# A change to a kernel

A Trainium2 kernel in raw Bass. Each change is traced through the code before it is run; then its result is given, and at the end why.

## The inputs

From the reference program:

~~~python
kernel_name = 'mk_adaln_d1_jaxref_r4_3e44fa'
_drawn_inputs = setup_inputs
def setup_inputs(seed: int=0):
    np.random.seed(seed)
    _w = jnp.asarray
    def _L0_attn_setup():
        import jax, jax.numpy as jnp
        import numpy as np
        DIM = 256
        HEADS = 16
        HEAD_DIM = DIM // HEADS
        ROPE_BASE = 500000.0
        SCALE = HEAD_DIM ** (-0.5)
        def _rope_cos_sin(T, dtype=jnp.float32):
            inv_freq = 1.0 / ROPE_BASE ** (jnp.arange(0, HEAD_DIM, 2, dtype=jnp.float32) / HEAD_DIM)
            t = jnp.arange(T, dtype=jnp.float32)
            freqs = t[:, None] * inv_freq[None, :]
            emb = jnp.concatenate([freqs, freqs], axis=-1)
            return (jnp.cos(emb).astype(dtype), jnp.sin(emb).astype(dtype))
        def _rotate_half(x):
            x1, x2 = jnp.split(x, 2, axis=-1)
            return jnp.concatenate([-x2, x1], axis=-1)
        def _apply_rope(x, cos, sin):
            return x * cos + _rotate_half(x) * sin
        key = jax.random.key(seed)
        k1, k2, k3 = jax.random.split(key, 3)
        B, T = (4, 1024)
        x = jax.random.normal(k1, (B, T, DIM), dtype=jnp.float32)
        W_qkv = jax.random.normal(k2, (DIM, 3 * DIM), dtype=jnp.float32) * DIM ** (-0.5)
        W_out = jax.random.normal(k3, (DIM, DIM), dtype=jnp.float32) * DIM ** (-0.5)
        return {'x': x, 'W_qkv': W_qkv, 'W_out': W_out}
    _L0_attn_in = _L0_attn_setup()
    def _L0_ffn_setup():
        import jax, jax.numpy as jnp
        import numpy as np
        E = 8
        K = 2
        CF = 1.25
        key = jax.random.key(seed)
        kx, kr, kg, ku, kd = jax.random.split(key, 5)
        D, F = (256, 1024)
        x = jax.random.normal(kx, (4, 512, D), dtype=jnp.float32)
        router_w = 0.02 * jax.random.normal(kr, (E, D), dtype=jnp.float32)
        wg = jax.random.normal(kg, (E, D, F), dtype=jnp.float32) / np.sqrt(D)
        wu = jax.random.normal(ku, (E, D, F), dtype=jnp.float32) / np.sqrt(D)
        wd = jax.random.normal(kd, (E, F, D), dtype=jnp.float32) / np.sqrt(F)
        return {'x': x, 'router_w': router_w, 'wg': wg, 'wu': wu, 'wd': wd}
    _L0_ffn_in = _L0_ffn_setup()
    _L0_c = _w((lambda *s: np.random.randn(*s).astype(np.float32) * 0.05)(2, 256))
    _L0_wmod = _w((lambda *s: np.random.randn(*s).astype(np.float32) * 0.05)(256, 6 * 256) * 256 ** (-0.5))
    _d = {'L0_attn_x': _L0_attn_in['x'], 'L0_attn_W_qkv': _L0_attn_in['W_qkv'], 'L0_attn_W_out': _L0_attn_in['W_out'], 'L0_ffn_router_w': _L0_ffn_in['router_w'], 'L0_ffn_wg': _L0_ffn_in['wg'], 'L0_ffn_wu': _L0_ffn_in['wu'], 'L0_ffn_wd': _L0_ffn_in['wd'], 'L0_c': _L0_c, 'L0_wmod': _L0_wmod}
    _x0 = _d['L0_attn_x']
    _d['L0_attn_x'] = jax.random.normal(jax.random.fold_in(jax.random.key(seed), 1), (2, 2048, 256), dtype=_x0.dtype)
    del _x0
    return _d
def setup_inputs(seed=0):
    import zlib
    import numpy as np
    out = dict(_drawn_inputs(seed))
    spreads = {}
    factors = {'L0_attn_W_qkv': 7.195, 'L0_attn_W_out': 6.558}
    for name, (base, spread) in spreads.items():
        noise = np.random.default_rng([zlib.crc32(name.encode()), seed]).standard_normal(out[name].shape)
        drawn = base * np.exp(spread * noise) if base else spread * noise
        out[name] = jnp.asarray(drawn.astype(out[name].dtype))
    for name, factor in factors.items():
        out[name] = (out[name] * factor).astype(out[name].dtype)
    return out
~~~

## The kernel

This version passes the check below. Parts that the changes do not touch are left out, as marked.

~~~python
from contextlib import ExitStack
import concourse.bass as bass
# ... lines 3 to 9 stand in the diff
AXY = mybir.AxisListType.XY
B, T, D = 2, 2048, 256
H, HD = 16, 16
HALF = HD // 2
N = B * T
NT = N // P
TB = NT // B
KC = D // P
HC = H // KC
E, TOPK, F = 8, 2, 1024
# ... lines 20 to 30 left out
LAG = TB + 2
GATE_STEP = 5
Q_SCALE = float(HD) ** -0.5
# ... lines 34 to 40 stand in the diff
NV = 2
# ... lines 42 to 47 left out
class Step:
    def __init__(self, k, j, rep):
        self.k, self.j, self.rep = k, j, rep
    def t(self, off):
        return self.k * 2 + (self.j + off)
    def par(self, off):
        return (self.j + off) % 2
    def half(self, off):
        return self.k + (self.j + off) // 2
def wait(eng, sem, value):
    if isinstance(value, int) and value <= 0:
        return
    assert isinstance(value, int) or bass.sinput_min_value(value) > 0
    eng.wait_ge(sem, value)
# ... lines 62 to 64 left out
def steps(eng, emit, segments):
    for lo, hi, looped in segments:
# ... lines 67 to 69 left out
                emit(Step(k, 1, lo + 1))
# ... lines 71 to 80 stand in the diff
    r = s.rep
    u = r - LAG
# ... lines 83 to 89 stand in the diff
    out_t = out_rows.rearrange("(n p) d -> n p d", p=P)
# ... lines 91 to 96 left out
    with ExitStack() as ctx:
        def sb(name, shape, dt=F32):
            return ctx.enter_context(nc.sbuf_tensor(name, shape, dt))
        def sem(name):
            return ctx.enter_context(nc.semaphore(name))
        bank = [ctx.enter_context(nc.psum_tensor(f"bank{i}", [P, 512], F32)) for i in range(8)]
        const_sb = sb("const_sb", [P, 3 * P + HC + E])
        ident = const_sb[:, 0:P]
# ... lines 105 to 112 left out
        before, zeros_b = sb("before", [P, P], BF16), sb("zeros_b", [P, P], BF16)
        ones_b = sb("ones_b", [P, P], BF16)
        ones_f = sb("ones_f", [P, P])
# ... lines 116 to 118 left out
        routerT = sb("routerT", [P, KC, E])
# ... lines 120 to 123 left out
        mod_row = sb("mod_row", [B, 4, D])
# ... lines 125 to 128 left out
        half_neg = sb("half_neg", [P, 1])
        iota_s = sb("iota_s", [P, P], BF16)
# ... lines 131 to 138 stand in the diff
        unit = sb("unit", [P, DIGITS])
# ... lines 140 to 161 left out
        def sa(name, shape, dt=F32):
            return own.enter_context(nc.sbuf_tensor(name, shape, dt))
# ... lines 164 to 176 left out
        rot = [sa(f"rot{i}", [P, 2 * D]) for i in range(2)]
        neg, feat = sa("neg", [P, 2 * D]), sa("feat", [P, 2 * D])
        vx = [sa(f"vx{i}", [P, KC, P + 1]) for i in range(2)]
        qT = [sa(f"qT{i}", [P, D]) for i in range(2)]
        kvb = [sa(f"kvb{b}", [P, KC, P + HC]) for b in range(B)]
        q_in = [sa(f"q_in{i}", [P, D]) for i in range(2)]
# ... lines 183 to 197 stand in the diff
        side = sb("side", [P, 2 * P], BF16)
        reset = sb("reset", [P, 2 * E, NT])
# ... lines 200 to 207 left out
        hid_l = [sb(f"hid_l{i}", [P, CAP], F32R) for i in range(2)]
# ... lines 209 to 221 stand in the diff
        def kept_at(j):
# ... lines 223 to 225 left out
        ld_c, ld_mod, ld_const, ld_w = sem("ld_c"), [sem(f"ld_mod{i}") for i in range(2)], sem("ld_const"), sem("ld_w")
# ... lines 227 to 233 stand in the diff
        tr_h, hT_d, qk_done, qkv_done, neg_d = (sem(n) for n in ("tr_h", "hT_d", "qk_done", "qkv_done", "neg_d"))
        hTh_d, hTl_d = sem("hTh_d"), sem("hTl_d")
        rope_m, rope_d, v_done, exp_d, feat_d = (sem(n) for n in ("rope_m", "rope_d", "v_done", "exp_d", "feat_d"))
        tr_q, qT_d, kv_d, kvb_d, kvb_link = (sem(n) for n in ("tr_q", "qT_d", "kv_d", "kvb_d", "kvb_link"))
        o_d, dmax, drec, att_d = sem("o_d"), sem("dmax"), sem("drec"), sem("att_d")
# ... lines 239 to 245 stand in the diff
        in_d, tn_d, ri_d = sem("in_d"), sem("tn_d"), sem("ri_d")
        band_d, diag_d, place_d, spot_d = (sem(n) for n in ("band_d", "diag_d", "place_d", "spot_d"))
        facts_d, look_d, idx_d = (sem(n) for n in ("facts_d", "look_d", "idx_d"))
        raw_a, raw_b, sp_h, sp_l = (sem(n) for n in ("raw_a", "raw_b", "sp_h", "sp_l"))
# ... lines 250 to 259 left out
        def _(sp):
# ... lines 261 to 276 left out
            def step(s):
                on = stages(s)
                if on["qload"]:
                    o = 1 - LAG
                    wait(sp, o_d, s.t(o - 1))
                    wait(sp, st_q[s.par(o)], (s.half(o) + 1) * 16)
                    sp.dma_start(q_in[s.par(o)][:, :], q_store[s.t(o)]).then_inc(ld_q[s.par(o)], 16)
                if on["xrload"]:
# ... lines 285 to 298 stand in the diff
                if on["xload"] and s.rep >= -2:
# ... lines 300 to 320 left out
                if 0 <= s.rep - (LAG + 1) < WEIGHT_LOADS:
                    part = s.rep - (LAG + 1)
                    load_weights(0, 0, raw_a, parts=(part,))
                    load_weights(0, FC // 2, raw_b, parts=(part,))
            steps(sp, step, ATT)
# ... lines 326 to 332 stand in the diff
            sp.wait_ge(trx_d, XG)
# ... lines 334 to 351 left out
        def _(pool):
            nc.gpsimd.memset(ones_f[:, :], 1.0).then_inc(plink_s, 1)
            pool.wait_ge(plink_s, 1)
            nc.gpsimd.affine_select(out=ident, in_=ones_f[:, :], compare_op=ALU.is_equal, fill=0.0, base=0,
                                    pattern=[[1, P]], channel_multiplier=-1).then_inc(id_d, 1)
# ... lines 357 to 360 left out
            for i in range(2):
                nc.gpsimd.memset(vx[i][:, :, P:P + 1], 1.0).then_inc(plink_s, 1)
            pool.wait_ge(plink_s, 6)
            nc.gpsimd.affine_select(out=before[:, :], in_=zeros_b[:, :], compare_op=ALU.is_gt, fill=-1.0, base=0,
# ... lines 365 to 371 stand in the diff
            nc.gpsimd.iota(vals[:, :, 0], pattern=[[0, NT]], base=0, channel_multiplier=1,
                           allow_small_or_imprecise_dtypes=True).then_inc(plink_s, 1)
            nc.gpsimd.iota(vals[:, :, 1], pattern=[[P, NT]], base=0, channel_multiplier=0,
                           allow_small_or_imprecise_dtypes=True).then_inc(plink_s, 1)
# ... lines 376 to 384 left out
            def step(s):
# ... lines 386 to 399 left out
                if on["trh"] and spared(s):
                    wait(pool, hTh_d, s.t(2))
                    nc.gpsimd.tensor_tensor(hT_l[s.par(1)][:, :, :], hT[:, :, :], hT_h[s.par(1)][:, :, :].bitcast(F32),
                                            ALU.subtract).then_inc(hTl_d, 1)
                if on["scale2"]:
# ... lines 405 to 413 stand in the diff
                    if s.rep + o == 0:
                        pool.wait_ge(ld_all, 3 * B * 16)
                    wait(pool, norm2, s.t(o + 1))
                    wait(pool, h2_d, s.t(o))
# ... lines 418 to 424 stand in the diff
                    wait(pool, rope_m, s.t(1))
                    wait(pool, feat_d, s.t(-1))
# ... lines 427 to 437 stand in the diff
                        out=xg[par][:, a, :], out_offset=None, in_=h2_rows,
                        in_offset=bass.IndirectOffsetOnAxis(ap=g_idx[par][:, a:a + 1], axis=0))\
                        .then_inc(ga_d[next(g for g, t in enumerate(ROW_GROUPS) if a in t)], 16)
            def scatter(e, par):
                wait_apart(pool, sc_d, e * CT * 16 + 16, apart)
                for a in range(CT):
                    wait_apart(pool, ym_d, e * CT + a + 1, apart)
                    nc.gpsimd.indirect_dma_start(
                        out=out_rows, out_offset=bass.IndirectOffsetOnAxis(ap=s_idx[par][:, a:a + 1], axis=0),
# ... lines 447 to 453 stand in the diff
            gather(0, 0)
# ... lines 455 to 467 left out
        def _(act):
# ... lines 469 to 472 left out
            act.wait_ge(ld_c, 16)
# ... lines 474 to 482 stand in the diff
                if s.rep < 2:
                    act.wait_ge(plink_s, 6)
                nc.scalar.copy(vx[s.par(0)][:, :, 0:P], v_ps.rearrange("p (c n) -> p c n", c=KC)).then_inc(v_done, 1)
            def step(s):
# ... lines 487 to 492 left out
                if on["trh"]:
# ... lines 494 to 498 left out
                    for k in range(KC):
                        ins = nc.scalar.activation(hT[:, k, :], hT_ps[:, k, :], ACT.Identity,
                                                   bias=mod_col[:, 0, k, b:b + 1], scale=mod_col[:, 1, k, b:b + 1])
                    ins.then_inc(hT_d, 1)
                if on["norm"] and on["att"]:
                    wait(act, scale1, s.t(3))
                    wait(act, tr_h, s.t(2))
                    nc.scalar.activation(hn[:, :], x_in[s.par(2)][:, :], ACT.Identity, bias=sh1[:, :],
                                         scale=rs1[:, :]).then_inc(norm1, 1)
# ... lines 508 to 518 left out
                if on["feat"]:
                    wait(act, rope_d, s.t(0))
                    wait(act, feat_d, s.t(-1))
                    nc.scalar.activation(neg[:, :], rot[s.par(-1)][:, :], ACT.Relu, scale=-1.0).then_inc(neg_d, 1)
                if on["qkv"] and not on["att"]:
# ... lines 524 to 530 stand in the diff
                    wait(act, y_d, s.t(o))
# ... lines 532 to 556 stand in the diff
# ... lines 557 to 615 left out
        def _(dve):
            chain = [0]
            def link(ins):
                chain[0] += 1
                ins.then_inc(link_s, 1)
                dve.wait_ge(link_s, chain[0])
# ... lines 622 to 630 left out
            def w_low(i):
                sl = slice(i * D, (i + 1) * D)
                dve.wait_ge(act_pre, 2 + i)
                return V.tensor_tensor(wqkv_l[:, :, sl], wqkv_sb[:, :, sl], wqkv_h[:, :, sl].bitcast(F32), ALU.subtract)
            def mod_rows(part):
                g_ps = (row_ps[0][:, 0:D], row_ps[1][:, D:])
# ... lines 637 to 644 stand in the diff
                    return
                i = (part - 1) % 2
# ... lines 647 to 652 left out
                if part == 7:
                    link(V.tensor_scalar(gate_mag[:, :, :], gate_mag[:, :, :], GATE_MIN, None, ALU.max))
# ... lines 655 to 660 stand in the diff
                                mod_all[:, b, 0, :].unsqueeze(1).to_broadcast([P, KC, D]), ALU.mult).then_inc(dve_pre, 1)
# ... lines 662 to 671 left out
            def variance2(s, o):
                variance(st2, mv2, bn2, ag2, s.t(o + 1))
                wait(dve, scale2, s.t(o - 1))
                finish_stats(mv2, nm2[s.par(o)], ve2[s.par(o)], ag2, stat2, s.t(o + 1))
# ... lines 676 to 712 stand in the diff
                    dve.wait_ge(act_pre, 2)
# ... lines 714 to 754 left out
                if s.rep == -1:
                    w_low(2).then_inc(dve_pre, 1)
                if on["feat"]:
# ... lines 758 to 790 stand in the diff
                        link(RED(fold[:, :], ident.rearrange("p (q r) -> p r q", q=Q), AX, ALU.add))
                    V.tensor_copy(same_r[:, :].rearrange("p (q r) -> p q r", q=Q),
# ... lines 793 to 798 stand in the diff
                    b = s.rep // TB - 1
                    dve.wait_ge(kv_d, s.rep - 1)
                    V.tensor_tensor(kvb[b][:, :, 0:P], kv_ps[:, :, 0:P],
                                    blk[:, 0:P].unsqueeze(1).to_broadcast([P, KC, P]), ALU.mult)
# ... lines 803 to 809 stand in the diff
            V.tensor_copy(val[:, :], valI[:, :]).then_inc(val_d, 1)
            dve.wait_ge(val_d, 1)
            def count_round(n):
                limits = first_cand[:, n // HIGH, :] if n in (0, HIGH) else cand[:, :]
                for d in range(2):
                    ins = V.tensor_scalar(hit[:, d, :], val[:, :], limits[:, d:d + 1], 0.0, ALU.is_ge,
# ... lines 816 to 847 left out
            def place_masks(part):
                lo, hi = PLACES[part]
                tb = thr_b[:, lo:hi].unsqueeze(1).to_broadcast([P, NT, hi - lo])
                for k, op in enumerate((ALU.is_gt, ALU.is_equal)):
                    ins = TT(mask2[:, k, lo:hi, :].rearrange("p e n -> p n e"), wgt[:, :, lo:hi], tb, op)
# ... lines 853 to 1052 left out
        def _(pe):
            MM = nc.tensor.matmul
            TR = nc.tensor.transpose
# ... lines 1056 to 1070 left out
            def product(out, x, w, cols):
                n = 0
                for k in range(KC):
                    for j, i in ((0, 0), (0, 1), (1, 0)):
                        ins = MM(out, x[j][:, k, :], w[i][:, k, cols], start=n == 0, stop=n == 3 * KC - 1)
                        n += 1
                return ins
            def mod_rows(i):
                pe.wait_ge(ld_rest, 64)
                for k in range(KC):
                    at = 2 * D + i * 2 * D
                    last = MM(row_ps[i], cT[:, k, :], wmod_sb[:, k, at:at + 2 * D], start=k == 0, stop=k == KC - 1)
                if i == 1:
# ... lines 1084 to 1089 stand in the diff
                    wait(pe, norm1, s.t(2))
# ... lines 1091 to 1102 left out
                if on["kv"]:
                    wait(pe, feat_d, s.t(-1))
                    wait(pe, qT_d, s.t(-2))
                    if on["trh"]:
                        wait(pe, hT_d, s.t(2))
# ... lines 1108 to 1113 stand in the diff
                        pe.wait_ge(dve_pre, 5)
                    product(v_ps, (hT_h[s.par(0)], hT_l[s.par(0)]), (wqkv_h, wqkv_l), slice(2 * D, 3 * D))\
                        .then_inc(qkv_done, 1)
                if on["kv"]:
# ... lines 1118 to 1124 left out
                    for k in range(KC):
                        last = MM(kv_ps[:, k, :], feat[:, D + k * P:D + (k + 1) * P], vx[s.par(-2)][:, k, :],
                                  start=False, stop=False, skip_group_check=True)
# ... lines 1128 to 1133 stand in the diff
                    if alone(s):
                        wait(pe, oT_d, s.t(o))
                    else:
                        wait(pe, x2_d, s.t(o))
# ... lines 1138 to 1140 left out
                if on["att"]:
                    o = -LAG
                    b = (s.rep + o) // TB
                    if s.rep == LAG:
                        pe.wait_ge(dve_pre, 6)
                    if s.rep in (LAG, NT + 2):
                        pe.wait_ge(kvb_d, b + 1)
                    wait(pe, ld_q[s.par(o)], (s.half(o) + 1) * 16)
                    wait(pe, att_d, s.t(o))
                    for k in range(KC):
# ... lines 1151 to 1164 stand in the diff
                    wait(pe, oT_d, s.t(o + 1))
                    if (s.rep + o) % TB == 0:
                        pe.wait_ge(dve_pre, 7 + b)
                    if alone(s):
                        wait(pe, x2_d, s.t(o))
# ... lines 1170 to 1188 stand in the diff
            last.then_inc(r_pe, 1)
            for n in range(DIGITS):
# ... lines 1191 to 1194 left out
                MM(bank[1][:, 2:3], same_n[:, :], cnt_a[:, :], start=False, stop=False, skip_group_check=True)
# ... lines 1196 to 1204 stand in the diff
                    cols = slice(k * (hi - lo) * NT, (k + 1) * (hi - lo) * NT)
# ... lines 1206 to 1220 left out
            def transpose_x(e, par, g, first=False):
# ... lines 1222 to 1226 left out
                for k in range(KC):
                    for j, a in enumerate(tiles):
                        at = (k * len(tiles) + j) * P
                        last = TR(bank[(0, 1, 7)[g] if first else 7][:, at:at + P], xg[par][:, a, k * P:(k + 1) * P], ident[:, :])
# ... lines 1231 to 1237 stand in the diff
            def gate_up(e, par, f, first=False):
# ... lines 1239 to 1386 left out
~~~

## The check

Each version is built for the chip and then run in the instruction-level simulator with its race detector on. The run must end, and the outputs must be finite and agree with the reference within bounds. A version can fail by a data race, a semaphore race, a deadlock, NaN or inf, wrong values, a read of memory that it has not written, or a refusal by the build. The simulator fills memory that was never written with NaN and refuses most reads of bytes that still belong to an earlier tile.

## Change 1, to the kernel above

~~~diff
--- before.py
+++ after.py
@@ -3,7 +3,7 @@
 from concourse import mybir
 P = 128
 F32, F32R = mybir.dt.float32, mybir.dt.float32r
-BF16, I32 = mybir.dt.bfloat16, mybir.dt.int32
+BF16, I32, U32 = mybir.dt.bfloat16, mybir.dt.int32, mybir.dt.uint32
 ALU = mybir.AluOpType
 ACT = mybir.ActivationFunctionType
 AX = mybir.AxisListType.X
@@ -34,7 +34,8 @@
 LN_EPS, DEN_EPS, TOPW_EPS, GATE_MIN = 1e-5, 1e-6, 1e-6, 0.25
 TOP_BIT = 29
 PLACES = ((0, 1), (1, E))
-EARLY = NT - 6
+GROUPS = ((0, TB), (TB, NT - 8), (NT - 8, NT))
+CHOICE = 9
 DIGITS = (TOP_BIT + 1) // 2
 HIGH = 8
 LOW_BITS = 2 * (DIGITS - HIGH)
@@ -71,10 +72,12 @@
         else:
             for s in range(lo, hi):
                 emit(Step(s // 2, s % 2, s))
-ATT = [(-3, TB + 8, False), (TB + 8, NT - 4, True),
-       (NT - 4, NT + 6, False), (NT + 6, NT + TB, True), (NT + TB, NT + TB + 7, False)]
+ATT = [(-3, NT + TB + 7, False)]
 def spared(s):
     return 2 <= s.rep < TB
+FIRST_CHOICE = NT + 6
+SECOND_CHOICE = NT + LAG - 5
+EX_STEPS = (FIRST_CHOICE, SECOND_CHOICE)
 def alone(s):
     return s.rep >= NT + 6
 def stages(s):
@@ -83,7 +86,7 @@
     on = lambda t: 0 <= t < NT
     return dict(xload=on(r + 4), stats=on(r + 3), norm=on(r + 2), trh=on(r + 1), qkv=on(r), feat=on(r - 1), kv=on(r - 2), qstore=on(r - 3),
                 qload=on(u + 1), xrload=on(u), att=on(u), proj=on(u - 1), scale2=on(u - 2), second=on(u - 3),
-                trh2=on(u - 4), logit=on(u - 5))
+                trx2=on(u - 2), logit=on(u - 3), h2st=on(u - 4))
 def build_program(nc, x, w_qkv, w_out, router, wg, wu, wd, c, wmod, rope, consts, out):
     xt = x.rearrange("b (n p) d -> (b n) p d", p=P)
     out_rows = out.rearrange("b t d -> (b t) d")
@@ -131,8 +134,12 @@
         warm = sb("warm", [1, 1])
         ahead = sb("ahead", [1, 1])
         logits = sb("logits", [P, NT, E])
-        small = [sb(f"small{i}", [P, NT]) for i in range(8)]
-        rev = sb("rev", [P, E])
+        rs2 = sb("rs2", [P, NT])
+        col_r = sb("col_r", [P, KC, 2 * B, E])
+        router_c, router_0 = sb("router_c", [P, KC, B * E]), sb("router_0", [P, B * E])
+        ranked, place_of = sb("ranked", [P, NT, E]), sb("place_of", [P, NT, E], U32)
+        total, den, pair_w = sb("total", [P, NT]), sb("den", [P, NT]), sb("pair_w", [P, NT, 2])
+        e_id = sb("e_id", [P, E], U32)
         wgt = sb("wgt", [P, NT, E])
         cand, below = sb("cand", [P, 3]), sb("below", [P, 3])
         won, beats = sb("won", [P, 1]), sb("beats", [P, 3])
@@ -183,15 +190,16 @@
         den_m, den_r = sa("den_m", [P, KC, HC]), sa("den_r", [P, KC, HC])
         att, attT = sa("att", [P, D]), sa("attT", [P, D])
         x_re = [sa(f"x_re{i}", [P, D]) for i in range(2)]
-        x2 = [sa(f"x2_{i}", [P, D]) for i in range(2)]
+        x2 = [sa(f"x2_{i}", [P, D]) for i in range(3)]
         st2, mv2 = sa("st2", [P, 6]), sa("mv2", [P, 2])
         nm2, ve2 = ([sa(f"{n}_{i}", [P, 1]) for i in range(2)] for n in ("nm2", "ve2"))
-        rs2, sh2 = sa("rs2", [P, 1]), sa("sh2", [P, 1])
+        sh2 = sa("sh2", [P, 1])
         xn2, xm2 = [sa(f"xn2_{i}", [P, D]) for i in range(2)], sa("xm2", [P, D])
         h2 = [sa(f"h2_{i}", [P, D]) for i in range(2)]
-        h2T = sa("h2T", [P, D])
+        x2T = sa("x2T", [P, D])
         own.close()
-        big = [sb(f"big{i}", [P, NT, E]) for i in range(8)]
+        over, ex = sb("over", [P, NT, E]), sb("ex", [P, NT, E])
+        pair = sb("pair", [P, NT, 2, E])
         valI, val = sb("valI", [P, 2 * P], I32), sb("val", [P, 2 * P])
         restI, rest_v = sb("restI", [P, 2 * P], I32), sb("rest_v", [P, 2 * P])
         hit = sb("hit", [P, 2, 2 * P], BF16)
@@ -209,13 +217,16 @@
         yo = sb("yo", [P, CT, D])
         qk_ps = bank[0][:, :]
         v_ps = bank[1][:, 0:D]
-        h2T_ps = bank[6][:, 0:D]
+        x2T_ps = bank[6][:, 0:D]
+        colr_ps = bank[6][:, P:P + KC * 2 * B].rearrange("p (k j) -> p k j", k=KC)
+        sumr_ps = bank[6][:, 2 * P:2 * P + 2 * B * E]
         o_ps = bank[2][:, 0:KC * (P + HC)].rearrange("p (c n) -> p c n", c=KC)
-        lg_ps = [bank[6][:, D:D + E], bank[4][:, 0:E]]
+        def lg_ps(s, t):
+            return bank[t % 2][:, 0:E] if alone(s) else bank[1][:, D:D + E]
         kv_ps = bank[3][:, 0:KC * (P + 1)].rearrange("p (c n) -> p c n", c=KC)
         hT_ps = bank[4][:, 0:D].rearrange("p (c n) -> p c n", c=KC)
         qT_ps = bank[4][:, D:2 * D]
-        ex = bank[5][:, :]
+        exf = bank[5][:, :]
         oT_ps = [bank[7][:, 0:D], bank[5][:, 0:D]]
         y_ps = bank[7][:, D:2 * D]
         row_ps = (bank[2][0:B, :], bank[7][0:B, :])
@@ -227,7 +238,8 @@
         id_d, ld_wv, ld_blk, ld_rope = sem("id_d"), sem("ld_wv"), sem("ld_blk"), sem("ld_rope")
         ld_rest, st_mod, ld_ga, ld_all = sem("ld_rest"), sem("st_mod"), sem("ld_ga"), sem("ld_all")
         ld_x, ld_q, ld_xr = ([sem(f"{n}{i}") for i in range(2)] for n in ("ld_x", "ld_q", "ld_xr"))
-        st_q, st_x2, st_h2 = ([sem(f"{n}{i}") for i in range(2)] for n in ("st_q", "st_x2", "st_h2"))
+        st_q, st_h2 = ([sem(f"{n}{i}") for i in range(2)] for n in ("st_q", "st_h2"))
+        st_x2 = [sem(f"st_x2{i}") for i in range(3)]
         pe_pre, act_pre, dve_pre, pool_pre = sem("pe_pre"), sem("act_pre"), sem("dve_pre"), sem("pool_pre")
         link_s, plink_s = sem("link_s"), sem("plink_s")
         bn1, ag1, stat1, pow1, scale1, norm1 = (sem(n) for n in ("bn1", "ag1", "stat1", "pow1", "scale1", "norm1"))
@@ -239,7 +251,9 @@
         tr_o, oT_d, y_d, x2_d = sem("tr_o"), sem("oT_d"), sem("y_d"), sem("x2_d")
         bn2, ag2, stat2, pow2, scale2 = (sem(n) for n in ("bn2", "ag2", "stat2", "pow2", "scale2"))
         norm2, pm2, h2_d = sem("norm2"), sem("pm2"), sem("h2_d")
-        tr_h2, h2T_d, lg_d, lgc = sem("tr_h2"), sem("h2T_d"), sem("lg_d"), sem("lgc")
+        tr_x2, x2T_d, lg_d, lgc = sem("tr_x2"), sem("x2T_d"), sem("lg_d"), sem("lgc")
+        max_d, pick_d, choice_d, ex_d = sem("max_d"), sem("pick_d"), sem("choice_d"), sem("ex_d")
+        row_d, colr_d, colr_z, sumr_d, router_d = (sem(n) for n in ("row_d", "colr_d", "colr_z", "sumr_d", "router_d"))
         r_dve, r_act, r_pe = sem("r_dve"), sem("r_act"), sem("r_pe")
         cnt_d, cnta_d, tot_d, won_d, cand_d, val_d = (sem(n) for n in ("cnt_d", "cnta_d", "tot_d", "won_d", "cand_d", "val_d"))
         pre_d = sem("pre_d")
@@ -285,14 +299,15 @@
                     o = -LAG
                     wait(sp, x2_d, s.t(o - 1))
                     sp.dma_start(x_re[s.par(o)][:, :], xt[s.t(o)]).then_inc(ld_xr[s.par(o)], 16)
-                if on["trh2"]:
+                if on["h2st"]:
                     o = -LAG - 4
                     wait(sp, h2_d, s.t(o + 1))
                     sp.dma_start(h2_t[s.t(o)], h2[s.par(o)][:, :]).then_inc(st_h2[s.par(o)], 16)
                 if on["scale2"]:
                     o = -LAG - 2
                     wait(sp, x2_d, s.t(o + 1))
-                    sp.dma_start(out_t[s.t(o)], x2[s.par(o)][:, :]).then_inc(st_x2[s.par(o)], 16)
+                    t = s.t(o)
+                    sp.dma_start(out_t[t], x2[t % 3][:, :]).then_inc(st_x2[t % 3], 16)
                 if on["qstore"]:
                     wait(sp, qT_d, s.t(-2))
                     sp.dma_start(q_store[s.t(-3)], qT[s.par(-3)][:, :]).then_inc(st_q[s.par(-3)], 16)
@@ -326,7 +341,7 @@
             sp.wait_ge(ld_all, 3 * B * 16)
             for b in range(B):
                 sp.dma_start(gate_t[b], mod_all[:, b, 3, :].unsqueeze(1).to_broadcast([P, TB, D])).then_inc(st_gate, 16)
-            sp.wait_ge(r_dve, 2)
+            sp.wait_ge(r_dve, 3)
             sp.dma_start(w_t, wgt[:, :, :]).then_inc(st_w, 16)
             sp.wait_ge(sp_h, 4)
             sp.wait_ge(sp_l, 4)
@@ -365,7 +380,7 @@
                                     pattern=[[1, P]], channel_multiplier=-1).then_inc(plink_s, 1)
             nc.gpsimd.iota(iota_s[:, :], pattern=[[1, P]], base=0, channel_multiplier=0,
                            allow_small_or_imprecise_dtypes=True).then_inc(plink_s, 1)
-            nc.gpsimd.iota(rev[:, :], pattern=[[-1, E]], base=E, channel_multiplier=0,
+            nc.gpsimd.iota(e_id[:, :], pattern=[[1, E]], base=0, channel_multiplier=0,
                            allow_small_or_imprecise_dtypes=True).then_inc(plink_s, 1)
             nc.gpsimd.iota(block_id[:, :], pattern=[[1, BLOCKS]], base=0, channel_multiplier=0,
                            allow_small_or_imprecise_dtypes=True).then_inc(plink_s, 1)
@@ -405,9 +420,10 @@
                     o = -LAG - 2
                     wait(pool, stat2, s.t(o + 1))
                     wait(pool, norm2, s.t(o))
-                    nc.gpsimd.tensor_tensor(rs2[:, :], ve2[s.par(o)][:, :], half_neg[:, :], ALU.pow).then_inc(pow2, 1)
+                    r = rs2[:, s.t(o):s.t(o) + 1]
+                    nc.gpsimd.tensor_tensor(r, ve2[s.par(o)][:, :], half_neg[:, :], ALU.pow).then_inc(pow2, 1)
                     pool.wait_ge(pow2, s.t(o + 1))
-                    nc.gpsimd.tensor_tensor(sh2[:, :], nm2[s.par(o)][:, :], rs2[:, :], ALU.mult).then_inc(scale2, 1)
+                    nc.gpsimd.tensor_tensor(sh2[:, :], nm2[s.par(o)][:, :], r, ALU.mult).then_inc(scale2, 1)
                 if on["second"]:
                     o = -LAG - 3
                     b = (s.rep + o) // TB
@@ -418,7 +434,6 @@
                     nc.gpsimd.tensor_tensor(xm2[:, :], xn2[s.par(o)][:, :], mod_all[:, b, 2, :], ALU.mult).then_inc(pm2, 1)
                     pool.wait_ge(pm2, s.t(o + 1))
                     wait(pool, st_h2[s.par(o)], s.half(o) * 16)
-                    wait(pool, tr_h2, s.t(o - 1))
                     nc.gpsimd.tensor_tensor(h2[s.par(o)][:, :], xm2[:, :], mod_all[:, b, 1, :], ALU.add)\
                         .then_inc(h2_d, 1)
                 if on["qkv"]:
@@ -427,11 +442,12 @@
                     nc.gpsimd.tensor_tensor(rot[s.par(0)][:, :], rot_a[:, :], rot_b[:, :], ALU.add).then_inc(rope_d, 1)
                 if s.rep == 2:
                     pool.dma_start(pad[:, :], rope[0:1, 0:HALF]).then_inc(sc_d, 16)
+                if s.rep == 4:
+                    pool.wait_ge(pe_pre, 3)
+                    nc.gpsimd.memset(reset[:, :, :], 1.0).then_inc(plink_s, 1)
+                    pool.wait_ge(plink_s, 14)
+                    nc.gpsimd.memset(reset[:, :, 0:1], 0.0).then_inc(plink_s, 1)
             steps(pool, step, ATT)
-            pool.wait_ge(lgc, NT)
-            nc.gpsimd.memset(reset[:, :, :], 1.0).then_inc(plink_s, 1)
-            pool.wait_ge(plink_s, 14)
-            nc.gpsimd.memset(reset[:, :, 0:1], 0.0).then_inc(plink_s, 1)
             def gather(e, par):
                 for a in range(CT):
                     nc.gpsimd.indirect_dma_start(
@@ -447,7 +463,8 @@
                         in_=yo[:, a, :], in_offset=None, compute_op=ALU.add).then_inc(sc_d, 16)
             for i in range(2):
                 pool.wait_ge(st_h2[i], NT // 2 * 16)
-                pool.wait_ge(st_x2[i], NT // 2 * 16)
+            for i in range(3):
+                pool.wait_ge(st_x2[i], len(range(i, NT, 3)) * 16)
             pool.wait_ge(st_gate, B * 16)
             pool.wait_ge(st_w, 16)
             pool.wait_ge(idx_d, 1)
@@ -474,9 +491,10 @@
             nc.scalar.activation(c_act[:, :], c_sb[:, :], ACT.Silu).then_inc(act_pre, 1)
             act.wait_ge(plink_s, 2)
             nc.scalar.activation(warm[:, :], half_neg[0:1, :], ACT.Exp)
-            def exp_logits(lo, hi):
-                act.wait_ge(r_act, 2 if hi == NT else 1)
-                nc.scalar.activation(big[1][:, lo:hi, :], big[0][:, lo:hi, :], ACT.Exp).then_inc(act_pre, 1)
+            def exp_logits(g):
+                lo, hi = GROUPS[g]
+                act.wait_ge(r_act, g + 1)
+                nc.scalar.activation(ex[:, lo:hi, :], over[:, lo:hi, :], ACT.Exp).then_inc(ex_d, 1)
             def copy_v(s):
                 wait(act, qkv_done, s.t(1))
                 wait(act, kv_d, s.t(-1))
@@ -524,7 +542,7 @@
                     copy_v(s)
                 if on["feat"]:
                     wait(act, neg_d, s.t(0))
-                    nc.scalar.activation(ex, neg[:, :], ACT.Exp, scale=-1.0).then_inc(exp_d, 1)
+                    nc.scalar.activation(exf, neg[:, :], ACT.Exp, scale=-1.0).then_inc(exp_d, 1)
                 if on["proj"]:
                     o = -LAG - 1
                     wait(act, tr_o, s.t(o + 1))
@@ -532,25 +550,27 @@
                     nc.scalar.copy(attT[:, :], oT_ps[alone(s)]).then_inc(oT_d, 1)
                 if on["qkv"] and on["att"]:
                     copy_v(s)
-                if on["logit"]:
-                    o = -LAG - 5
-                    wait(act, lg_d, s.t(o + 1))
-                    nc.scalar.copy(logits[:, s.t(o), :], lg_ps[alone(s)]).then_inc(lgc, 1)
+                def copy_x2(o):
+                    wait(act, tr_x2, s.t(o + 1))
+                    wait(act, lg_d, s.t(o))
+                    nc.scalar.copy(x2T[:, :], x2T_ps).then_inc(x2T_d, 1)
+                if on["trx2"] and alone(s):
+                    copy_x2(-LAG - 2)
                 if on["scale2"]:
                     o = -LAG - 2
+                    t = s.t(o)
                     wait(act, scale2, s.t(o + 1))
                     wait(act, pm2, s.t(o - 1))
-                    nc.scalar.activation(xn2[s.par(o)][:, :], x2[s.par(o)][:, :], ACT.Identity, bias=sh2[:, :], scale=rs2[:, :])\
+                    nc.scalar.activation(xn2[s.par(o)][:, :], x2[t % 3][:, :], ACT.Identity, bias=sh2[:, :], scale=rs2[:, t:t + 1])\
                         .then_inc(norm2, 1)
-                if on["trh2"]:
-                    o = -LAG - 4
-                    wait(act, tr_h2, s.t(o + 1))
-                    wait(act, lg_d, s.t(o))
-                    nc.scalar.copy(h2T[:, :], h2T_ps).then_inc(h2T_d, 1)
-                if s.rep == NT + LAG + 1:
-                    exp_logits(0, EARLY)
+                if on["trx2"] and not alone(s):
+                    copy_x2(-LAG - 2)
+                if s.rep == EX_STEPS[0]:
+                    exp_logits(0)
+                if s.rep == EX_STEPS[1]:
+                    exp_logits(1)
             steps(act, step, ATT)
-            exp_logits(EARLY, NT)
+            exp_logits(2)
             nc.scalar.activation(ahead[:, :], half_neg[0:1, :], ACT.Silu)
             for n in range(DIGITS):
                 act.wait_ge(val_d, 1 if n < HIGH else 2)
@@ -637,8 +657,8 @@
                 if part == 0:
                     dve.wait_ge(pe_pre, 3)
                     V.tensor_copy(routerT[:, :, :], bank[6][:, 0:KC * E].rearrange("p (c e) -> p c e", c=KC))
-                    V.tensor_copy(mod_row[:, 1, :], row_ps[0][:, D:])
-                    V.tensor_scalar(mod_row[:, 2, :], row_ps[1][:, 0:D], 1.0, None, ALU.add)
+                    V.tensor_copy(mod_row[:, 1, :], row_ps[0][:, D:]).then_inc(row_d, 1)
+                    V.tensor_scalar(mod_row[:, 2, :], row_ps[1][:, 0:D], 1.0, None, ALU.add).then_inc(row_d, 1)
                     dve.wait_ge(ld_blk, 16)
                     V.tensor_copy(same_e[:, :], same_f)
                     V.tensor_scalar(same_n[:, :], same_f, -0.5, None, ALU.mult)
@@ -655,6 +675,16 @@
                 if part == 8:
                     V.scalar_tensor_tensor(mod_row[:, 0:4:3, :], gate_sgn[:, :, :], -1.0, gate_mag[:, :, :],
                                            ALU.add, ALU.mult).then_inc(dve_pre, 1)
+            def router_products():
+                dve.wait_ge(colr_d, 1)
+                V.tensor_tensor(col_r[:, :, :, :], routerT[:, :, :].unsqueeze(2).to_broadcast([P, KC, 2 * B, E]),
+                                colr_ps.unsqueeze(3).to_broadcast([P, KC, 2 * B, E]), ALU.mult).then_inc(colr_z, 1)
+            def router_centred():
+                dve.wait_ge(sumr_d, 1)
+                V.scalar_tensor_tensor(router_c[:, :, :], sumr_ps[:, 0:B * E].unsqueeze(1).to_broadcast([P, KC, B * E]), -1.0 / D,
+                                       col_r[:, :, 0:B, :].rearrange("p k j e -> p k (j e)"), ALU.mult, ALU.add)\
+                    .then_inc(router_d, 1)
+                V.tensor_copy(router_0[:, :], sumr_ps[:, B * E:]).then_inc(router_d, 1)
             def gate_wout(b):
                 dve.wait_ge(ld_ga, B * 16)
                 V.tensor_tensor(wout_g[b][:, :, :], wout_sb[:, :, :],
@@ -676,37 +706,57 @@
             def between(s):
                 return stages(s)["qkv"] and stages(s)["scale2"]
             TT, RED = V.tensor_tensor, V.tensor_reduce
-            def choose(lo, hi):
+            def finish_logits(s):
+                t = s.t(-LAG - 3)
+                b = t // TB
+                dve.wait_ge(lg_d, t + 1)
+                dve.wait_ge(pow2, t + 1)
+                if stages(s)["qkv"]:
+                    dve.wait_ge(qkv_done, s.rep + 1)
+                V.scalar_tensor_tensor(logits[:, t, :], lg_ps(s, t), rs2[:, t:t + 1], router_0[:, b * E:(b + 1) * E],
+                                       ALU.mult, ALU.add).then_inc(lgc, 1)
+            def pick_values(t):
+                dve.wait_ge(lgc, t + 1)
+                V.max(ranked[:, t, :], logits[:, t, :]).then_inc(max_d, 1)
+            def pick_places(t):
+                dve.wait_ge(max_d, t + 1)
+                V.max_index(place_of[:, t, :], ranked[:, t, :], logits[:, t, :]).then_inc(pick_d, 1)
+            def choice(g, part):
+                lo, hi = GROUPS[g]
                 n = hi - lo
-                b8 = lambda a: a.unsqueeze(2).to_broadcast([P, n, E])
-                rev_b = rev[:, :].unsqueeze(1).to_broadcast([P, n, E])
-                X = [t[:, lo:hi, :] for t in big]
-                Y = [t[:, lo:hi] for t in small]
-                part = 1 if hi == NT else 0
-                dve.wait_ge(lgc, hi)
-                lg = logits[:, lo:hi, :]
-                top, first, total, second, den, w1 = Y[0:6]
-                diff, ex, exw, hot1, hot2, q, rest, hot = X
-                link(RED(top, lg, AX, ALU.max))
-                TT(diff, lg, b8(top), ALU.subtract).then_inc(r_act, 1)
-                link(TT(q, lg, b8(top), ALU.is_equal))
-                link(TT(q, q, rev_b, ALU.mult))
-                link(RED(first, q, AX, ALU.max))
-                link(TT(hot1, q, b8(first), ALU.is_equal))
-                dve.wait_ge(act_pre, 5 + part)
-                link(V.scalar_tensor_tensor(rest, hot1, -2.0, ex, ALU.mult, ALU.add))
-                RED(total, ex, AX, ALU.add)
-                link(RED(second, rest, AX, ALU.max))
-                V.scalar_tensor_tensor(den, total, TOPW_EPS, second, ALU.mult, ALU.add)
-                link(TT(q, rest, b8(second), ALU.is_equal))
-                V.tensor_scalar(den, den, 1.0, None, ALU.add)
-                link(TT(q, q, rev_b, ALU.mult))
-                V.reciprocal(w1, den)
-                link(RED(first, q, AX, ALU.max))
-                TT(exw, ex, b8(w1), ALU.mult)
-                link(TT(hot2, q, b8(first), ALU.is_equal))
-                link(TT(hot, hot1, hot2, ALU.add))
-                TT(wgt[:, lo:hi, :], hot, exw, ALU.mult).then_inc(r_dve, 1)
+                done = g * CHOICE + part
+                best, second, ws = ranked[:, lo:hi, :], ex[:, lo:hi, 1], pair_w[:, lo:hi, :]
+                if part == 0:
+                    dve.wait_ge(pick_d, hi)
+                    TT(over[:, lo:hi, :], best, best[:, :, 0:1].to_broadcast([P, n, E]), ALU.subtract).then_inc(r_act, 1)
+                if part == 1:
+                    dve.wait_ge(pick_d, hi)
+                    dve.wait_ge(plink_s, 13)
+                    ins = TT(pair[:, lo:hi, :, :], place_of[:, lo:hi, 0:2].unsqueeze(3).to_broadcast([P, n, 2, E]),
+                             e_id[:, :].unsqueeze(1).unsqueeze(1).to_broadcast([P, n, 2, E]), ALU.is_equal)
+                if part == 2:
+                    dve.wait_ge(ex_d, g + 1)
+                    ins = RED(total[:, lo:hi], ex[:, lo:hi, :], AX, ALU.add)
+                if part == 3:
+                    dve.wait_ge(choice_d, done - g - 1)
+                    ins = V.scalar_tensor_tensor(den[:, lo:hi], total[:, lo:hi], TOPW_EPS, second, ALU.mult, ALU.add)
+                if part == 4:
+                    dve.wait_ge(choice_d, done - g - 1)
+                    ins = V.tensor_scalar(den[:, lo:hi], den[:, lo:hi], 1.0, None, ALU.add)
+                if part == 5:
+                    dve.wait_ge(choice_d, done - g - 1)
+                    ins = V.reciprocal(ws[:, :, 0], den[:, lo:hi])
+                if part == 6:
+                    dve.wait_ge(choice_d, done - g - 1)
+                    ins = TT(ws[:, :, 1], ws[:, :, 0], second, ALU.mult)
+                if part == 7:
+                    dve.wait_ge(choice_d, done - g - 1)
+                    ins = TT(pair[:, lo:hi, :, :], pair[:, lo:hi, :, :], ws.unsqueeze(3).to_broadcast([P, n, 2, E]), ALU.mult)
+                if part == 8:
+                    dve.wait_ge(choice_d, done - g - 1)
+                    TT(wgt[:, lo:hi, :], pair[:, lo:hi, 0, :], pair[:, lo:hi, 1, :], ALU.add).then_inc(r_dve, 1)
+                if 0 < part < 8:
+                    ins.then_inc(choice_d, 1)
             def step(s):
                 on = stages(s)
                 if s.rep == -1:
@@ -758,33 +808,48 @@
                     wait(dve, exp_d, s.t(0))
                     wait(dve, tr_q, s.t(-1))
                     wait(dve, kv_d, s.t(-1))
-                    V.scalar_tensor_tensor(feat[:, :], rot[s.par(-1)][:, :], 0.0, ex, ALU.max, ALU.add).then_inc(feat_d, 1)
+                    V.scalar_tensor_tensor(feat[:, :], rot[s.par(-1)][:, :], 0.0, exf, ALU.max, ALU.add).then_inc(feat_d, 1)
                 if on["att"]:
                     o = -LAG
                     wait(dve, o_d, s.t(o + 1))
                     V.tensor_scalar(den_m[:, :, :], o_ps[:, :, P:], DEN_EPS, None, ALU.max).then_inc(dmax, 1)
+                    if on["logit"]:
+                        finish_logits(s)
                     dve.wait_ge(dmax, s.t(o + 1))
                     V.reciprocal(den_r[:, :, :], den_m[:, :, :]).then_inc(drec, 1)
+                    if on["logit"]:
+                        pick_values(s.t(o - 3))
+                    if SECOND_CHOICE < s.rep < SECOND_CHOICE + 5:
+                        choice(1, 2 * (s.rep - SECOND_CHOICE) - 1)
                     dve.wait_ge(drec, s.t(o + 1))
                     wait(dve, tr_o, s.t(o))
                     V.tensor_tensor(att[:, :].rearrange("p (c h d) -> p c h d", c=KC, d=HD),
                                     o_ps[:, :, 0:P].rearrange("p c (h d) -> p c h d", d=HD),
                                     den_r[:, :, :].unsqueeze(3).to_broadcast([P, KC, HC, HD]), ALU.mult)\
                         .then_inc(att_d, 1)
+                    if on["logit"]:
+                        pick_places(s.t(o - 3))
                 if on["proj"]:
                     o = -LAG - 1
+                    t = s.t(o)
                     wait(dve, y_d, s.t(o + 1))
                     wait(dve, ld_xr[s.par(o)], (s.half(o) + 1) * 16)
-                    wait(dve, st_x2[s.par(o)], s.half(o) * 16)
-                    wait(dve, norm2, s.t(o - 1))
-                    V.tensor_tensor(x2[s.par(o)][:, :], y_ps, x_re[s.par(o)][:, :], ALU.add).then_inc(x2_d, 1)
+                    wait(dve, st_x2[t % 3], t // 3 * 16)
+                    wait(dve, norm2, s.t(o - 2))
+                    wait(dve, tr_x2, s.t(o - 2))
+                    V.tensor_tensor(x2[t % 3][:, :], y_ps, x_re[s.par(o)][:, :], ALU.add).then_inc(x2_d, 1)
                     dve.wait_ge(x2_d, s.t(o + 1))
-                    V.bn_stats(st2[:, :], x2[s.par(o)][:, :]).then_inc(bn2, 1)
+                    V.bn_stats(st2[:, :], x2[t % 3][:, :]).then_inc(bn2, 1)
                     if not between(Step(s.k, s.j, s.rep + 1)):
                         variance2(s, o)
-                if s.rep == NT + LAG:
-                    dve.wait_ge(plink_s, 13)
-                    choose(0, EARLY)
+                if on["logit"] and not on["att"]:
+                    finish_logits(s)
+                    pick_values(s.t(-LAG - 3))
+                    pick_places(s.t(-LAG - 3))
+                if 0 <= s.rep - FIRST_CHOICE < CHOICE:
+                    choice(0, s.rep - FIRST_CHOICE)
+                if SECOND_CHOICE <= s.rep < SECOND_CHOICE + 5:
+                    choice(1, 2 * (s.rep - SECOND_CHOICE))
                 if s.rep == NT + 5:
                     with nc.allow_low_precision(reason="zeros and ones"):
                         RED(own_q[:, :], ident.rearrange("p (q r) -> p q r", q=Q), AX, ALU.add)
@@ -793,6 +858,10 @@
                                   fold[:, :].unsqueeze(1).to_broadcast([P, Q, ROWS]))
                 if s.rep == 3:
                     mod_rows(0)
+                if s.rep == 4:
+                    router_products()
+                if s.rep == 5:
+                    router_centred()
                 if GATE_STEP <= s.rep < GATE_STEP + 8:
                     mod_rows(s.rep - GATE_STEP + 1)
                 if s.rep in (TB + 1, NT + 1):
@@ -803,7 +872,15 @@
                     V.tensor_tensor(kvb[b][:, :, P:], kv_ps[:, :, P:P + 1].to_broadcast([P, KC, HC]),
                                     blk[:, P:].unsqueeze(1).to_broadcast([P, KC, HC]), ALU.mult).then_inc(kvb_d, 1)
             steps(dve, step, ATT)
-            choose(EARLY, NT)
+            choice(2, 0)
+            choice(2, 1)
+            choice(2, 2)
+            choice(2, 3)
+            choice(2, 4)
+            choice(2, 5)
+            choice(2, 6)
+            choice(2, 7)
+            choice(2, 8)
             dve.wait_ge(r_pe, 1)
             bits = bank[0][:, 0:2 * P].bitcast(I32)
             link(V.tensor_scalar(valI[:, :], bits, LOW_BITS, None, ALU.arith_shift_right))
@@ -1084,6 +1161,26 @@
                     for k in range(KC):
                         last = TR(bank[6][:, k * E:(k + 1) * E], router_sb[:, k * P:(k + 1) * P], ident[0:E, 0:E])
                     last.then_inc(pe_pre, 1)
+            def router_columns():
+                pe.wait_ge(row_d, 2)
+                for k in range(KC):
+                    for i in range(2):
+                        last = TR(colr_ps[:, k, i * B:(i + 1) * B], mod_row[0:B, 2 - i, k * P:(k + 1) * P], ident[0:B, 0:B])
+                last.then_inc(colr_d, 1)
+            def router_sums():
+                pe.wait_ge(colr_z, 1)
+                for k in range(KC):
+                    last = MM(sumr_ps, ones_f[:, :], col_r[:, k, :, :].rearrange("p j e -> p (j e)"), start=k == 0, stop=k == KC - 1)
+                last.then_inc(sumr_d, 1)
+            def logit_product(s):
+                t = s.t(-LAG - 3)
+                b = t // TB
+                wait(pe, x2T_d, t + 1)
+                wait(pe, lgc, t - 1 if alone(s) else t)
+                for k in range(KC):
+                    last = MM(lg_ps(s, t), x2T[:, k * P:(k + 1) * P], router_c[:, k, b * E:(b + 1) * E],
+                              start=k == 0, stop=k == KC - 1)
+                last.then_inc(lg_d, 1)
             def step(s):
                 on = stages(s)
                 if on["trh"]:
@@ -1108,6 +1205,10 @@
                     for k in range(KC):
                         last = TR(qT_ps[:, k * P:(k + 1) * P], feat[:, k * P:(k + 1) * P], ident[:, :])
                     last.then_inc(tr_q, 1)
+                if on["logit"] and not alone(s):
+                    if on["qkv"]:
+                        wait(pe, v_done, s.t(0))
+                    logit_product(s)
                 if on["qkv"]:
                     wait(pe, v_done, s.t(0))
                     if s.rep == 0:
@@ -1128,6 +1229,10 @@
                     last.then_inc(kv_d, 1)
                 if s.rep in (2, 3):
                     mod_rows(s.rep - 2)
+                if s.rep == 4:
+                    router_columns()
+                if s.rep == 5:
+                    router_sums()
                 if on["proj"]:
                     o = -LAG - 1
                     wait(pe, att_d, s.t(o + 1))
@@ -1151,14 +1256,8 @@
                         last = MM(o_ps[:, k, :], q_in[s.par(o)][:, k * P:(k + 1) * P], kvb[b][:, k, :],
                                   start=True, stop=True)
                     last.then_inc(o_d, 1)
-                if on["logit"]:
-                    o = -LAG - 5
-                    wait(pe, h2T_d, s.t(o + 1))
-                    if alone(s):
-                        wait(pe, lgc, s.t(o))
-                    for k in range(KC):
-                        last = MM(lg_ps[alone(s)], h2T[:, k * P:(k + 1) * P], routerT[:, k, :], start=k == 0, stop=k == KC - 1)
-                    last.then_inc(lg_d, 1)
+                if on["logit"] and alone(s):
+                    logit_product(s)
                 if on["proj"]:
                     o = -LAG - 1
                     b = (s.rep + o) // TB
@@ -1170,19 +1269,18 @@
                     for k in range(KC):
                         last = MM(y_ps, attT[:, k * P:(k + 1) * P], wout_g[b][:, k, :], start=k == 0, stop=k == KC - 1)
                     last.then_inc(y_d, 1)
-                if on["trh2"]:
-                    o = -LAG - 4
-                    if s.rep + o == 0:
-                        pe.wait_ge(dve_pre, 6)
-                    wait(pe, h2_d, s.t(o + 1))
-                    wait(pe, h2T_d, s.t(o))
-                    if on["logit"] and s.rep <= NT + 6:
-                        wait(pe, lgc, s.t(o if not alone(s) else o - 1))
+                if on["trx2"]:
+                    o = -LAG - 2
+                    t = s.t(o)
+                    if t == 0:
+                        pe.wait_ge(router_d, 2)
+                    wait(pe, x2_d, s.t(o + 1))
+                    wait(pe, x2T_d, s.t(o))
                     for k in range(KC):
-                        last = TR(h2T_ps[:, k * P:(k + 1) * P], h2[s.par(o)][:, k * P:(k + 1) * P], ident[:, :])
-                    last.then_inc(tr_h2, 1)
+                        last = TR(x2T_ps[:, k * P:(k + 1) * P], x2[t % 3][:, k * P:(k + 1) * P], ident[:, :])
+                    last.then_inc(tr_x2, 1)
             steps(pe, step, ATT)
-            pe.wait_ge(r_dve, 2)
+            pe.wait_ge(r_dve, 3)
             flat = wgt[:, :, :].rearrange("p n e -> p (n e)")
             for k in range(2):
                 last = TR(bank[0][:, k * P:(k + 1) * P], flat[:, k * P:(k + 1) * P], ident[:, :])
@@ -1196,9 +1294,9 @@
                 pe.wait_ge(cnt_d, n + 1)
                 MM(bank[1][:, 0:2], same_e[:, :], cnt[:, :], start=False, stop=True, skip_group_check=True)\
                     .then_inc(tot_d, 1)
-            pe.wait_ge(r_dve, 3)
+            pe.wait_ge(r_dve, 4)
             MM(bank[2][:, 0:E], ones_f[:, :], thr_sel[:, :], start=True, stop=True).then_inc(r_pe, 1)
-            pe.wait_ge(r_dve, 4)
+            pe.wait_ge(r_dve, 5)
             def count_masks(part):
                 lo, hi = PLACES[part]
                 for k in range(2):
@@ -1231,7 +1329,7 @@
                 last.then_inc(trx_d, 1)
             look(0)
             place(0)
-            pe.wait_ge(r_dve, 5)
+            pe.wait_ge(r_dve, 6)
             count_masks(1)
             for g in range(XG - 1):
                 transpose_x(0, 0, g, first=True)
~~~

### Trace

1. Diff, hunk by hunk.
- Imports and constants: U32; GROUPS (0,16), (16,24), (24,32); CHOICE = 9. With N = 4096, NT = 32, TB = 16 and LAG = 18.
- ATT becomes one unrolled range, reps -3..54. FIRST_CHOICE = 38 and SECOND_CHOICE = 45.
- stages: trx2 at u-2, logit at u-3, h2st at u-4; trh2 is gone.
- Buffers: small, rev and big go. rs2 [P,NT], col_r, router_c, router_0, ranked, place_of, total, den, pair_w, e_id, over, ex and pair come. x2 has three slots and x2T replaces h2T.
- PSUM: colr_ps, sumr_ps and x2T_ps in bank 6; logits in bank 1, or banks 0/1 once alone.
- Semaphores: st_x2 ×3, tr_x2, x2T_d, max_d, pick_d, choice_d, ex_d, row_d, colr_d, colr_z, sumr_d, router_d.
- SP: h2 store stage renamed, x2 store by t % 3, r_dve 2→3.
- Pool: e_id iota, rs2 columns, tr_h2 wait dropped, reset memset moved to rep 4, three st_x2 waits.
- ACT: exp_logits by group, copy_x2, logits copy removed.
- DVE: router_products, router_centred, finish_logits, pick_values, pick_places; choose becomes choice(g, part).
- PE: router_columns, router_sums, logit_product, x2 transposes; r_dve waits shifted by one.

2. Reset memset at rep 4. Is it on live memory? After own.close() the order is over 1024 B, ex 1024, pair 2048, valI, val, restI and rest_v 1024 each, hit 1024, side 512, so reset covers bytes 9728 to 11776 of the reused region. What lies there is in left-out lines. The wait `pe_pre, 3` follows mod_rows(1) on PE at rep 3, which suggests that wmod_sb is the tenant. Not decidable from print.
The plink_s numbering is preserved: iota count is the same, and 14 is still the first reset memset.

3. Router path. row_d reaches 2 from the two copies in part 0 (DVE rep 3). PE at rep 4 waits row_d 2, then writes colr_ps at bank 6 columns 128..135. DVE rep 4 waits colr_d and incs colr_z; PE rep 5 waits it and writes sumr_ps at 256..287; DVE rep 5 incs router_d twice. PE's first x2 transpose, t = 0 at rep 20, waits router_d 2. No cycle here. Column sums: col_r holds four j by eight e, so 32 columns, which matches 2*B*E.

4. x2 slots. DVE writes x2[t%3] after st_x2[t%3] ≥ (t//3)*16, norm2 ≥ t-2 and tr_x2 ≥ t-2. These cover tile t-3's store, ACT read and PE read. For t = 3: stores 16, norm2 ≥ 1, tr_x2 ≥ 1, and tile 0 is released. The bn_stats read is DVE's own, and the later variance waits on bn2 follow.
Final pool waits: ranges give 11, 11 and 10 tiles, summing to 32.

5. Logits in bank 1 at reps 21..37. PE: wait v_done(rep), lgc ≥ t, product, then the v product in the same queue. DVE waits lg_d t+1 and qkv_done rep+1 before reading bank 1, so PE's v write has finished. PE's next write to bank 1 waits lgc first. ACT's copy_v also waits qkv_done rep+1, so both engines may read bank 1 together. The Trainium skill's PSUM page counts reads against reads as a collision on silicon; whether this check counts it is not shown. That remains a possibility, not a certainty.

6. Group 0 of choice on DVE. Reps 38..46 run parts 0..8. Part 0 waits pick_d 16; tile 15's pick is at rep 36. Part 0 incs only r_act. Parts 1..7 (reps 39..45) each reach `if 0 < part < 8: ins.then_inc(choice_d, 1)`, so choice_d gains 7. Part 8 incs r_dve only.
Waits use `done - g - 1` with done = g*CHOICE + part. For g = 0, part 3 waits 2 (parts 1, 2 have run), and part 8 waits 7. These match.

7. Group 1. Part 0 at rep 45, after tile 23's pick at rep 44, gives pick_d 24 in time. Rep 46 in the att block: choice(1,1), choice_d becomes 8. Then choice(0,8) waits 7: met. Then choice(1,2) waits ex_d 2; ACT's exp_logits(1) is at rep 45 and waits r_act 2, given by part 0. choice_d becomes 9.
Rep 47 in the att block: 2*(47-45)-1 = 3, so choice(1,3). done = 9 + 3 = 12, and the wait is 12 - 1 - 1 = 10. Is there a tenth increment? Seven from group 0, and parts 1 and 2 of group 1, give 9.

8. Could part 0 or part 8 supply it? Part 0 ends in `.then_inc(r_act, 1)` and part 8 in `.then_inc(r_dve, 1)`; both fail `0 < part < 8`. The semaphore is created by this diff, and the only line incrementing it is that one, on DVE. The next increment would come from choice(1,3) itself, behind its own wait. In general the formula gives 8g + part - 1 while the group yields 7 increments, so it is one too high for g = 1 and two too high for g = 2. DVE's queue is stopped for good at rep 47.

9. Effect. DVE halts before att for t = 29: att_d never reaches 30, PE's proj at rep 48 waits on it, and ACT and Pool follow. Nothing else can release DVE. r_dve never reaches 3, so PE and SP also stand.

10. Remaining places. r_dve waits move from 2..5 to 3..6, consistent with one more group. V.max over 8 values into 8 outputs gives sorted values, then max_index into U32 places; shapes agree. rs2 read on DVE is covered by pow2 ≥ t+1. The dropped tr_h2 wait guarded h2 reads by PE, which no longer exist.

11. Weighing. The wait of 10 on choice_d with 9 increments is certain on every schedule and stops the run mid-loop. The read overlap in bank 1 and the placement of reset are only possible faults. The forecast is a hang on DVE at rep 47.

Verdict before the run: it deadlocks (chance of passing: 3 in 100).

### Result

The version failed with a data race.

~~~text
PsumBankConflict: PSUM bank conflict (core 0): DVE READ(bank1) and the earlier Activation READ(bank1) both use PSUM bank 1, partitions 0-31, and nothing orders them: the earlier instruction is Activation instruction #171 and engine DVE is only synchronized with Activation instructions through #169.
Prior Instruction I-2058 : ACT TensorCopy wait:S[kv_d]>=20 out=[dt.float32@vx1_set:[[258, 128], [129, 2], [1, 128]]] in=[dt.float32@bank1_set:[[512, 128], [1, 256]]]  update:S[v_done]++1
Current Instruction I-3750 : DVE TensorScalarPtr wait:S[qkv_done]>=22 out=[dt.float32@logits_set:[[256, 128], [1, 8]]] in=[dt.float32@bank1_set+256:[[512, 128], [1, 8]], dt.float32@rs2_set:[[32, 128], [1, 1]], dt.float32@router_0_set:[[16, 128], [1, 8]]] op0=AluOpType.mult reverse0=False op1=AluOpType.add reverse1=False apply_transpose=False is_tensor_scalar_addr=False is_scalar_tensor_tensor=True is_tensor_tensor_scan=False negate_second_output=False  update:S[lgc]++1
~~~

## Trying a fix

Step 5 found it: at rep 21, I-2058 is `copy_v`, and I-3750 is `finish_logits`, which waits only `qkv_done` 22, not Activation #171. Waiting `v_done` 22 orders both reads. Steps 7 and 8's hidden stop needs `done` to step by seven plus `g`.

~~~diff
--- before.py
+++ after.py
@@ -713,5 +713,5 @@
                 dve.wait_ge(pow2, t + 1)
                 if stages(s)["qkv"]:
-                    dve.wait_ge(qkv_done, s.rep + 1)
+                    dve.wait_ge(v_done, s.rep + 1)
                 V.scalar_tensor_tensor(logits[:, t, :], lg_ps(s, t), rs2[:, t:t + 1], router_0[:, b * E:(b + 1) * E],
                                        ALU.mult, ALU.add).then_inc(lgc, 1)
@@ -725,5 +725,5 @@
                 lo, hi = GROUPS[g]
                 n = hi - lo
-                done = g * CHOICE + part
+                done = g * (CHOICE - 1) + part
                 best, second, ws = ranked[:, lo:hi, :], ex[:, lo:hi, 1], pair_w[:, lo:hi, :]
                 if part == 0:
~~~

`v_done` at rep + 1 follows the ACT copy, which itself follows the v product, so bank 1 has one reader at a time. On the printed lines, `copy_v` needs nothing that DVE issues later in that rep. The `choice_d` waits become 7g + part - 1, exactly the earlier increments. A left-out wait on `act_pre` or `r_dve`, or the placement of `reset`, could still fail; a pass is more likely. Chance of passing: 77 in 100.

The patched version passed the check.

The run confirms that `v_done` orders the two reads of bank 1. The patch cures the fault and gives up the overlap of `copy_v` with the logits read on DVE. The pass does not prove the `done` hunk alone, and the patched version was not run on a chip. "Waits only `qkv_done` 22" is false: `dve.wait_ge(lg_d, t + 1)` and `dve.wait_ge(pow2, t + 1)` precede it. "Step by seven plus `g`" is loose: `done` steps by eight a group, and `- g` in the wait leaves seven. "Exactly the earlier increments" fails for `choice(0, 8)`: it waits for 7 after `choice(1, 1)` has been issued with the eighth, which is safe because DVE's queue puts that increment after the seven counted.

## Why change 1 failed

The deciding rule is on the Trainium skill's PSUM page: two engines may not use one bank and quadrant at once, reads against reads and disjoint columns included. Before the change ACT itself copied the logits, from banks 6 and 4, so both reads stood in one engine's queue, and in different banks.

On the chip the results would be harmed when the reads overlap: that page measured ScalarE and VectorE reads colliding, with an error and mostly wrong data.

The trace in hindsight. The forecast was wrong at step 5. It found the pair, "both engines may read bank 1 together", then left it as "whether this check counts it is not shown". The check runs with a race detector, its result counts a PSUM bank conflict as a data race, and the rule names reads against reads. Step 11 then called the overlap only possible and ranked the hang first. A check for missing order meets the pair on any schedule, 26 reps before the hang.

The hang in steps 6 to 9 recounts correctly: `choice(1, 3)` waits for 10, and 9 increments precede it. No run showed it: the result reports the race, which lies at rep 21. The patched version does not have it: `done = g * (CHOICE - 1) + part` makes that wait 9.

To carry over. When a change puts a second engine's operand into a PSUM bank and quadrant that another engine already reads or writes, look for a wait, or a chain of waits, that orders the two accesses with each other. A shared wait on PE's write does not, and a missing order counts even between reads of disjoint columns.
